# A change to a kernel

A Trainium2 kernel in raw Bass. Each change is traced through the code before it is run; then its result is given, and at the end why.

## The inputs

From the reference program:

~~~python
kernel_name = 'mk_audio_tower_d2_tok_audfeat512_r4_4fab04'
~~~

The reference program's inputs, by name, type and shape:

~~~text
x: float32 [4, 750, 128]
L0_tok_W_z: float32 [128, 128, 2]
L0_tok_b_z: float32 [128]
L0_tok_W_f: float32 [128, 128, 2]
L0_tok_b_f: float32 [128]
L0_tok_W_o: float32 [128, 128, 2]
L0_tok_b_o: float32 [128]
L0_attn_Wqk: float32 [128, 256]
L0_attn_bqk: float32 [256]
L0_attn_Wv: float32 [128, 128]
L0_attn_bv: float32 [128]
L0_attn_Wo: float32 [128, 128]
L0_attn_bo: float32 [128]
L0_attn_rotations: float32 [8, 4, 16]
L0_ffn_router_w: float32 [128, 4]
L0_ffn_router_b: float32 [4]
L0_ffn_enc_w1: float32 [4, 128, 256]
L0_ffn_enc_b1: float32 [4, 256]
L0_ffn_enc_w2: float32 [4, 256, 256]
L0_ffn_enc_b2: float32 [4, 256]
L0_ffn_enc_g: float32 [4, 256]
L0_ffn_enc_beta: float32 [4, 256]
L0_ffn_attn_in_w: float32 [4, 256, 768]
L0_ffn_attn_in_b: float32 [4, 768]
L0_ffn_attn_out_w: float32 [4, 256, 256]
L0_ffn_attn_out_b: float32 [4, 256]
L0_ffn_lstm_wi_f: float32 [4, 256, 1024]
L0_ffn_lstm_wh_f: float32 [4, 256, 1024]
L0_ffn_lstm_b_f: float32 [4, 1024]
L0_ffn_lstm_wi_b: float32 [4, 256, 1024]
L0_ffn_lstm_wh_b: float32 [4, 256, 1024]
L0_ffn_lstm_b_b: float32 [4, 1024]
L0_ffn_sig_w1: float32 [4, 512, 256]
L0_ffn_sig_b1: float32 [4, 256]
L0_ffn_sig_w2: float32 [4, 256, 256]
L0_ffn_sig_b2: float32 [4, 256]
L0_ffn_tan_w1: float32 [4, 512, 256]
L0_ffn_tan_b1: float32 [4, 256]
L0_ffn_tan_w2: float32 [4, 256, 256]
L0_ffn_tan_b2: float32 [4, 256]
L0_ffn_dec_w1: float32 [4, 256, 256]
L0_ffn_dec_b1: float32 [4, 256]
L0_ffn_dec_w2: float32 [4, 256, 128]
L0_ffn_dec_b2: float32 [4, 128]
L0_ffn_dec_g: float32 [4, 128]
L0_ffn_dec_beta: float32 [4, 128]
L1_attn_W_Q: float32 [128, 128]
L1_attn_W_K: float32 [128, 128]
L1_attn_W_V: float32 [128, 128]
L1_ffn_pos_w: float32 [128, 1, 3]
L1_ffn_pos_b: float32 [128]
L1_ffn_qkv_w: float32 [384, 128]
L1_ffn_qkv_b: float32 [384]
L1_ffn_wo_w: float32 [128, 128]
L1_ffn_wo_b: float32 [128]
~~~

## The kernel

This version passes the check below. Parts that the changes do not touch are left out, as marked.

~~~python
from contextlib import ExitStack
import concourse.bass as bass
from concourse import mybir
ALU = mybir.AluOpType
ACT = mybir.ActivationFunctionType
F32 = mybir.dt.float32
F16 = mybir.dt.float16
BF16 = mybir.dt.bfloat16
AX = mybir.AxisListType.X
P = 128
B, T, E = 4, 749, 4
D_EXPERT = 2 * P
BANK = 512
HD = 16
EPS = 1e-5
COLS_OF = ((0, BANK), (BANK, T))
QUAD = 4
TILES = -(-T // P)
# ... lines 19 to 23 left out
STACK = HD * len(Q_PARTS)
HROWS = 2 * HD
TP = TILES * P
MAX_PARTS = 2
AHEAD = 4
# ... lines 29 to 35 left out
def start_from_one(nc, sems):
    for s in sems:
        for each in s if isinstance(s, list) else (s,):
            for one in each if isinstance(each, list) else (each,):
# ... lines 40 to 44 left out
def stage_tok(nc, x, w_tok, b_tok, h_out):
    with ExitStack() as ctx:
        sems = []
        ctx.callback(end_stage, nc, sems)
        sb = lambda n, shape, dt=F32: ctx.enter_context(nc.sbuf_tensor(f"tok_{n}", shape, dt))
        def sem(n):
            sems.append(nc.alloc_semaphore(f"tok_{n}"))
            return sems[-1]
# ... lines 53 to 102 left out
        def _(dve):
            for b in range(B):
# ... lines 105 to 108 left out
                nc.vector.tensor_tensor(inp[:, k], gate[:, k, 0], fz[:, k], ALU.subtract).then_inc(step, 1)
# ... lines 110 to 115 left out
def stage_norm(nc, name, h_in, n_out, o_in=None, sum_in=None, w_o=None, cols=None, h_out=None, conv=False):
    with ExitStack() as ctx:
        sems = []
        ctx.callback(end_stage, nc, sems)
        sb = lambda n, shape, dt=F32: ctx.enter_context(nc.sbuf_tensor(f"{name}_{n}", shape, dt))
        def sem(n):
            sems.append(nc.alloc_semaphore(f"{name}_{n}"))
            return sems[-1]
# ... lines 124 to 220 left out
                    mean(b + 1)
                if norm:
                    variance(b)
        @block.scalar
        def _(act):
            if norm:
                act.wait_ge(edge_done, 1)
            def square(b):
                act.wait_ge(d_done, b + 1)
                if b >= 2:
                    act.wait_ge(var_mm, b - 1)
                nc.scalar.activation(sq[:, b % 2], d_sb[:, b % 2], ACT.Square).then_inc(sq_done, 1)
            if norm:
                square(0)
            for b in range(B if norm else 0):
                if b + 1 < B:
                    square(b + 1)
                act.wait_ge(var_mm, b + 1)
                if b >= 2:
                    act.wait_ge(ready, b - 1)
                nc.scalar.activation(r_sb[:, b % 2], v_ps[:, 0:T], ACT.Sqrt, bias=eps_sb[:]).then_inc(root_done, 1)
        @block.vector
        def _(dve):
            nc.vector.memset(avg[:], 1.0 / P)
            nc.vector.memset(eps_sb[:], EPS)
            nc.vector.memset(n_sb[:], 0.0).then_inc(edge_done, 1)
            dve.wait_ge(edge_done, 1)
            if cols is not None:
                dve.wait_ge(w_loaded, W_LOADS)
            def share(b):
                dve.wait_ge(loaded[b], LOADS)
                nc.vector.reciprocal(sum_sb[:, b], sum_sb[:, b]).then_inc(share_step, 1)
                dve.wait_ge(share_step, 2 * b + 1)
                nc.vector.tensor_tensor(o_sb[:, b], o_sb[:, b], sum_sb[:, b], ALU.mult).then_inc(share_step, 1)
            def differ(b):
                k = b % 2
                if o_in is not None:
                    dve.wait_ge(o_mm, b + 1)
                    dve.wait_ge(loaded[b], LOADS)
                    nc.vector.scalar_tensor_tensor(h_sb[:, b], o_ps[k][:, 0:T], col_sb[:, 0:1], h_sb[:, b],
                                                   ALU.add, ALU.add).then_inc(h_done, 1)
                if norm:
                    dve.wait_ge(mean_mm, b + 1)
                    if b >= 2:
                        dve.wait_ge(ready, b - 1)
                    nc.vector.tensor_tensor(d_sb[:, k], h_sb[:, b], m_ps[:, 0:T], ALU.subtract).then_inc(d_done, 1)
            if o_in is not None:
                share(0)
                share(1)
            differ(0)
            for b in range(B):
                k = b % 2
                if o_in is not None and b + 2 < B:
                    share(b + 2)
                if b + 1 < B:
                    differ(b + 1)
                if not norm:
                    continue
                dve.wait_ge(root_done, b + 1)
                nc.vector.reciprocal(r_sb[:, k], r_sb[:, k]).then_inc(r_done, 1)
                dve.wait_ge(r_done, b + 1)
                if b >= 2:
                    dve.wait_ge(n_stored[k], 16 * (b // 2))
                done = n_done if conv else ready
                nc.vector.tensor_tensor(n_sb[:, k, 1:T + 1], d_sb[:, k], r_sb[:, k], ALU.mult).then_inc(done, 1)
                if conv:
                    dve.wait_ge(n_done, b + 1)
                    nc.vector.tensor_scalar(y_sb[:, k], n_sb[:, k, 0:T], col_sb[:, 2:3], col_sb[:, 1:2],
                                            ALU.mult, ALU.add).then_inc(conv_step, 1)
                    for tap in (1, 2):
                        dve.wait_ge(conv_step, 3 * b + tap)
                        nc.vector.scalar_tensor_tensor(y_sb[:, k], n_sb[:, k, tap:T + tap], col_sb[:, 2 + tap:3 + tap],
                                                       y_sb[:, k], ALU.mult, ALU.add).then_inc(conv_step, 1)
                    dve.wait_ge(conv_step, 3 * b + 3)
                    nc.vector.tensor_tensor(y_sb[:, k], n_sb[:, k, 1:T + 1], y_sb[:, k], ALU.add).then_inc(ready, 1)
def stage_qkv(nc, name, src, w_qkv, cols, v_bias, q_parts, k_parts, v_aug, experts, heads, scale):
    KC = src.shape[1]
    F = heads * HD
    MC = F // P
    G = heads // 4
# ... lines 301 to 306 stand in the diff
        sb = lambda n, shape, dt=F32: ctx.enter_context(nc.sbuf_tensor(f"{name}_{n}", shape, dt))
        def sem(n):
            sems.append(nc.alloc_semaphore(f"{name}_{n}"))
            return sems[-1]
        w_sb = sb("w", [P, experts, KC, 3 * F])
        col_sb = sb("cols", [P, experts, 2 * MC])
        vb_sb = sb("vb", [P, experts, F])
# ... lines 314 to 321 stand in the diff
        s_loaded = [sem(f"s_loaded{k}") for k in range(2)]
        qk_mm = sem("qk_mm")
# ... lines 324 to 335 stand in the diff
        trips = B // 2
        def put_source(sp, n, i):
            bb, e = divmod(n, experts)
            sp.dma_start(s_sb[:, n % 2], src[e].rearrange("k p b t -> p k b t")[:, :, bass.ds(2 * i + bb, 1), :]
                         .rearrange("p k o t -> p k (o t)")).then_inc(s_loaded[n % 2], 16)
        @block.sync
        def _(sp):
            put_source(sp, 0, 0)
            for e in range(experts):
                sp.dma_start(w_sb[:, e], w_qkv[e].rearrange("(k p) n -> p k n", p=P)).then_inc(w_loaded[e], 16)
                sp.dma_start(col_sb[:, e], cols[e]).then_inc(w_loaded[e], 16)
                sp.dma_start(vb_sb[:, e], v_bias[e:e + 1].partition_broadcast(P)).then_inc(w_loaded[e], 16)
                if e == 0:
                    put_source(sp, 1, 0)
            def trip(i, last):
                for n in range(JOBS):
                    job = i * JOBS + n
                    bb, e = divmod(n, experts)
                    u = (2 * i + bb) * G + e * U
                    u = u if last else sp.snap(u)
                    for m in range(max(QK + 1, NT)):
                        if m < NT:
# ... lines 358 to 364 stand in the diff
                            g = 2 * (qk % MC)
# ... lines 366 to 372 stand in the diff
                        put_source(sp, n + 2 - JOBS, i + 1)
            if trips > 1:
# ... lines 375 to 383 stand in the diff
                for n in range(JOBS):
                    bb, e = divmod(n, experts)
                    job = i * JOBS + n
                    if n < experts:
                        pe.wait_ge(w_loaded[e], 48)
                    pe.wait_ge(s_loaded[n % 2], i * (16 * (JOBS // 2)) + 16 * (n // 2 + 1))
                    for m in range(max(QK, NT)):
                        if m < QK:
                            if n or m >= 2:
                                pe.wait_ge(whole_done, QK * job + m)
                            else:
                                pe.wait_ge(whole_done, QK * job + 1)
                            for lo, hi in COLS_OF:
                                for c in range(KC):
                                    mm = nc.tensor.matmul(qk_ps[m % 2][:, lo:hi], w_sb[:, e, c, m * P:(m + 1) * P],
                                                          s_sb[:, n % 2, c, lo:hi], start=(c == 0), stop=(c == KC - 1))
                            mm.then_inc(qk_mm, 1)
                        if m < NT:
                            lo, hi = TT[m]
                            if n or m >= 2:
                                pe.wait_ge(v_done, NT * job + m)
                            else:
                                pe.wait_ge(v_done, NT * job + 1)
                            for c in range(KC):
                                mm = nc.tensor.matmul(v_ps[m % 2][0:hi - lo, 0:F], s_sb[:, n % 2, c, lo:hi],
                                                      w_sb[:, e, c, 2 * F:3 * F], start=(c == 0), stop=(c == KC - 1))
                            mm.then_inc(v_mm, 1)
        @block.scalar
        def _(act):
            with act.Fori(0, trips) as i:
                for n in range(JOBS):
                    job = i * JOBS + n
                    for m in range(QK):
# ... lines 417 to 426 stand in the diff
            dve.wait_ge(ones_done, 1)
            with dve.Fori(0, trips) as i:
                for n in range(JOBS):
                    bb, e = divmod(n, experts)
                    job = i * JOBS + n
                    if n < experts:
                        dve.wait_ge(w_loaded[e], 48)
# ... lines 434 to 440 stand in the diff
                            k = m % 2
                            dve.wait_ge(qk_mm, QK * job + m + 1)
                            nc.vector.tensor_scalar(whole[:, k], qk_ps[k][:, 0:T], col_sb[:, e, m:m + 1],
                                                    scale if m < MC else 1.0, ALU.add, ALU.mult).then_inc(whole_done, 1)
# ... lines 445 to 452 stand in the diff
                        if 1 <= m <= QK:
# ... lines 454 to 460 stand in the diff
        sems = []
        ctx.callback(end_stage, nc, sems)
        sb = lambda n, shape, dt=F32: ctx.enter_context(nc.sbuf_tensor(f"enc_{n}", shape, dt))
        def sem(n):
            sems.append(nc.alloc_semaphore(f"enc_{n}"))
            return sems[-1]
        w1_sb = sb("w1", [P, E, D])
        w2_sb = sb("w2", [P, E, 2, D])
        col_sb = sb("cols", [P, E, 8])
        avg = sb("avg", [P, P])
        eps_sb = sb("eps", [P, 1])
        n_sb = sb("n", [P, B, T])
        a_sb = sb("a", [P, 2, 2, T])
        x_sb = sb("x", [P, 2, 2, T])
        sq = sb("sq", [P, 2, T])
        r_sb = sb("r", [P, T])
        h_sb = sb("h", [P, 2, 2, T])
        a_ps = [ctx.enter_context(nc.psum_tensor(f"enc_a_ps{k}", [P, 2 * BANK], F32)) for k in range(2)]
        m_ps = ctx.enter_context(nc.psum_tensor("enc_m_ps", [P, 2 * BANK], F32))
        w_loaded = [sem(f"w_loaded{e}") for e in range(E)]
        n_loaded = [sem(f"n_loaded{b}") for b in range(B)]
        const_done = sem("const_done")
        a_mm, a_out, x_mm, x_out = sem("a_mm"), sem("a_out"), sem("x_mm"), sem("x_out")
        mean_mm, var_mm = sem("mean_mm"), sem("var_mm")
        d_done, sq_done, y_done, h_done = sem("d_done"), sem("sq_done"), sem("y_done"), sem("h_done")
        root_done, r_done = sem("root_done"), sem("r_done")
        stored = [sem(f"stored{k}") for k in range(2)]
        JOBS = B * E
        block = ctx.enter_context(nc.Block())
        @block.sync
        def _(sp):
            sp.dma_start(n_sb[:, 0], n_in[:, 0]).then_inc(n_loaded[0], 16)
            for e in range(E):
                sp.dma_start(w1_sb[:, e], w1[e]).then_inc(w_loaded[e], 16)
                sp.dma_start(w2_sb[:, e], w2[e].rearrange("(k p) n -> p k n", p=P)).then_inc(w_loaded[e], 16)
                sp.dma_start(col_sb[:, e], cols[e]).then_inc(w_loaded[e], 16)
            for b in range(1, B):
                sp.dma_start(n_sb[:, b], n_in[:, b]).then_inc(n_loaded[b], 16)
            for n in range(JOBS):
                sp.wait_ge(h_done, n * 2 + 2)
                sp.dma_start(e_out[n % E].rearrange("c p b t -> p c b t")[:, :, n // E:n // E + 1]
                             .rearrange("p c o t -> p c (o t)"), h_sb[:, n % 2]).then_inc(stored[n % 2], 16)
            for k in range(2):
                sp.wait_ge(stored[k], 16 * (JOBS // 2))
        @block.tensor
        def _(pe):
            pe.wait_ge(const_done, 1)
            def first(e):
                if e < E:
                    pe.wait_ge(w_loaded[e], 48)
                if e % E == 0:
                    pe.wait_ge(n_loaded[e // E], 16)
                for m in range(2):
                    if e:
                        pe.wait_ge(x_out, (e - 1) * 2 + m + 1)
                    for lo, hi in COLS_OF:
                        mm = nc.tensor.matmul(a_ps[m][:, lo:hi], w1_sb[:, e % E, m * P:(m + 1) * P], n_sb[:, e // E, lo:hi],
                                              start=True, stop=True)
                    mm.then_inc(a_mm, 1)
            def second(e):
                for m in range(2):
                    pe.wait_ge(a_out, e * 2 + 2)
                    for lo, hi in COLS_OF:
                        for c in range(2):
                            mm = nc.tensor.matmul(a_ps[m][:, lo:hi], w2_sb[:, e % E, c, m * P:(m + 1) * P],
                                                  a_sb[:, e % 2, c, lo:hi], start=(c == 0), stop=(c == 1))
                    mm.then_inc(x_mm, 1)
            def mean(e):
                pe.wait_ge(x_out, e * 2 + 2)
                pe.wait_ge(root_done, e)
                for lo, hi in COLS_OF:
                    for c in range(2):
                        mm = nc.tensor.matmul(m_ps[:, lo:hi], avg[:], x_sb[:, e % 2, c, lo:hi], start=(c == 0), stop=(c == 1))
                mm.then_inc(mean_mm, 1)
            def variance(e):
                pe.wait_ge(sq_done, e * 2 + 2)
                for lo, hi in COLS_OF:
                    for c in range(2):
                        mm = nc.tensor.matmul(m_ps[:, lo:hi], avg[:], sq[:, c, lo:hi], start=(c == 0), stop=(c == 1))
                mm.then_inc(var_mm, 1)
            first(0)
            second(0)
            first(1)
            for e in range(JOBS):
                mean(e)
                if e + 1 < JOBS:
                    second(e + 1)
                variance(e)
                if e + 2 < JOBS:
                    first(e + 2)
        @block.scalar
        def _(act):
            act.wait_ge(const_done, 1)
            def hidden(e):
                for m in range(2):
                    act.wait_ge(a_mm, e * 2 + m + 1)
                    nc.scalar.activation(a_sb[:, e % 2, m], a_ps[m][:, 0:T], ACT.Relu, bias=col_sb[:, e % E, m:m + 1]
                                         ).then_inc(a_out, 1)
            def scaled(e):
                for m in range(2):
                    act.wait_ge(y_done, e * 2 + m + 1)
# ... lines 562 to 586 stand in the diff
            nc.vector.memset(eps_sb[:], EPS)
            nc.vector.memset(avg[:], 1.0 / D).then_inc(const_done, 1)
            for e in range(JOBS):
                dve.wait_ge(mean_mm, e + 1)
                for m in range(2):
                    nc.vector.tensor_tensor(x_sb[:, e % 2, m], x_sb[:, e % 2, m], m_ps[:, 0:T], ALU.subtract
                                            ).then_inc(d_done, 1)
                dve.wait_ge(root_done, e + 1)
                nc.vector.reciprocal(r_sb[:], r_sb[:]).then_inc(r_done, 1)
                dve.wait_ge(r_done, e + 1)
                dve.wait_ge(sq_done, e * 2 + 2)
                for m in range(2):
                    nc.vector.tensor_tensor(x_sb[:, e % 2, m], x_sb[:, e % 2, m], r_sb[:], ALU.mult).then_inc(y_done, 1)
def stage_lstm_inputs(nc, o_in, sum_in, w_o, w_i, cols, xw):
    D = D_EXPERT
    with ExitStack() as ctx:
        sems = []
        ctx.callback(end_stage, nc, sems)
        sb = lambda n, shape, dt=F32: ctx.enter_context(nc.sbuf_tensor(f"xw_{n}", shape, dt))
        def sem(n):
            sems.append(nc.alloc_semaphore(f"xw_{n}"))
            return sems[-1]
        wo_sb = sb("wo", [P, E, 2, D])
        wi_sb = sb("wi", [P, E, 2, 2, 4 * D])
        col_sb = sb("cols", [P, E, 18])
        o_sb = sb("o", [P, 2, 2, B, CT])
        sum_sb = sb("sum", [P, 2, 2, B, CT])
        a_sb = sb("a", [P, 2, 2, CW])
        x_sb = sb("x", [P, 2, 2, CT, 8, B])
        a_ps = [ctx.enter_context(nc.psum_tensor(f"xw_a_ps{k}", [P, BANK], F32)) for k in range(2)]
        x_ps = [ctx.enter_context(nc.psum_tensor(f"xw_x_ps{k}", [P, BANK], F32)) for k in range(4)]
        w_loaded = [sem(f"w_loaded{e}") for e in range(E)]
        cols_loaded = sem("cols_loaded")
        o_loaded = [sem(f"o_loaded{k}") for k in range(2)]
        share_step = sem("share_step")
        a_mm, a_out = sem("a_mm"), sem("a_out")
        x_mm = sem("x_mm")
        x_out = sem("x_out")
        stored = [sem(f"stored{k}") for k in range(2)]
        start_from_one(nc, (a_out, stored, x_out,))
        block = ctx.enter_context(nc.Block())
        trips = T // CT
        half = E // 2
        def put_o(sp, i, e):
            for c in range(2):
                for dst, src in ((o_sb, o_in), (sum_sb, sum_in)):
                    sp.dma_start(dst[:, e % 2, c], src[e].rearrange("b (c p) t -> c p b t", p=P)[c][:, :, bass.ds(i * CT, CT)]
                                 ).then_inc(o_loaded[e % 2], 16)
        @block.sync
        def _(sp):
            for e in range(E):
                sp.dma_start(col_sb[:, e], cols[e]).then_inc(cols_loaded, 16)
            put_o(sp, 0, 0)
            for e in range(E):
                sp.dma_start(wo_sb[:, e], w_o[e].rearrange("(k p) n -> p k n", p=P)).then_inc(w_loaded[e], 16)
                for d in range(2):
                    sp.dma_start(wi_sb[:, e, d], w_i[d][e].rearrange("(k p) n -> p k n", p=P)).then_inc(w_loaded[e], 16)
                if e == 0:
                    put_o(sp, 0, 1)
            def trip(i, last):
                for e in range(E):
                    job = i * E + e
                    sp.wait_ge(a_mm, job * 2 + 2)
                    if e + 2 < E:
                        put_o(sp, i, e + 2)
                    elif not last:
                        put_o(sp, i + 1, e + 2 - E)
                    for d in range(2):
                        sp.wait_ge(x_out, job * 16 + 8 * d + 8 + 1)
                        sp.dma_start(xw[d, e][:, bass.ds(i * CT, CT)].rearrange("p t g -> p (t g)"),
                                     x_sb[:, e % 2, d].rearrange("p t m b -> p (t m b)")).then_inc(stored[e % 2], 16)
            with sp.Fori(0, trips - 1) as i:
                trip(i, False)
            trip(trips - 1, True)
            for k in range(2):
                sp.wait_ge(stored[k], 32 * half * trips + 1)
        @block.tensor
        def _(pe):
            with pe.Fori(0, trips) as i:
                def attend(e):
# ... lines 667 to 691 left out
        def put_x(eng, i, e, n):
# ... lines 693 to 695 left out
            if n < 2:
                eng.wait_ge(stored[e % 2], i * (32 * half) + 32 * (e // 2) + 1)
# ... lines 698 to 719 left out
        def _(dve):
            with dve.Fori(0, trips) as i:
                def share(e):
                    dve.wait_ge(o_loaded[e % 2], i * (64 * half) + 64 * (e // 2 + 1))
# ... lines 724 to 729 left out
def stage_decode(nc, mem, n_in, h_in, w_s1, w_s2, w_t1, w_t2, w_d1, w_d2, w_r, cols, h_out):
    D = D_EXPERT
    S1, S2, T1, T2, D1, D2, GG, BETA, RB = 0, 2, 4, 6, 8, 10, 11, 12, 13
    with ExitStack() as ctx:
        sems = []
        ctx.callback(end_stage, nc, sems)
        sb = lambda n, shape, dt=F32: ctx.enter_context(nc.sbuf_tensor(f"dec_{n}", shape, dt))
        def sem(n):
            sems.append(nc.alloc_semaphore(f"dec_{n}"))
            return sems[-1]
# ... lines 740 to 784 left out
        trips = T // CT
        half = E // 2
# ... lines 787 to 827 left out
        def _(pe):
# ... lines 829 to 836 left out
            def trip(i, first_trip):
# ... lines 838 to 843 left out
                def first(e, ns):
# ... lines 845 to 847 left out
                    if 0 in ns:
                        pe.wait_ge(m_loaded[e % 2], i * (64 * half) + 64 * (e // 2 + 1))
# ... lines 850 to 908 left out
        def _(act):
# ... lines 910 to 919 left out
            def trip(i, first_trip):
# ... lines 921 to 925 left out
                def hidden(e, ns):
                    job = i * E + e
                    for n in ns:
                        act.wait_ge(u_mm, job * 4 + n + 1)
                        act.wait_ge(v_mm, job * 4 + 1)
                        at = (S1, T1)[n // 2] + n % 2
                        nc.scalar.activation(hid[:, n], u_ps[n][:, 0:CW], ACT.Relu, bias=col_sb[:, e, at:at + 1]
                                             ).then_inc(hid_out, 1)
                hidden(0, (0, 1))
                if not first_trip:
                    root(i, -1)
                hidden(0, (2, 3))
                for e in range(E):
# ... lines 939 to 947 left out
                    if e + 1 < E:
                        hidden(e + 1, (0, 1))
                    if e:
                        root(i, e - 1)
                    if e + 1 < E:
                        hidden(e + 1, (2, 3))
# ... lines 954 to 959 left out
        def _(dve):
# ... lines 961 to 965 left out
            def sub(i, e):
                dve.wait_ge(mean_mm, i * E + e + 1)
                nc.vector.tensor_tensor(x_sb[:, e % 2], x_sb[:, e % 2], m_ps[:, 0:CW], ALU.subtract).then_inc(sub_done, 1)
# ... lines 969 to 992 left out
            def trip(i, first_trip):
# ... lines 994 to 1008 left out
                for e in range(E):
                    nc.vector.tensor_tensor(log[:, e], log[:, e], top[:, 0], ALU.subtract).then_inc(soft, 1)
# ... lines 1011 to 1047 left out
def stage_retention(nc, n_in, h_in, w_q, w_k, w_v, decay, h_out):
    TT = [(lo, min(lo + P, T)) for lo in range(0, T, P)]
    NT = len(TT)
    OFF = P * (NT - 1)
    with ExitStack() as ctx:
        sems = []
        ctx.callback(end_stage, nc, sems)
        sb = lambda n, shape, dt=F32: ctx.enter_context(nc.sbuf_tensor(f"ret_{n}", shape, dt))
        def sem(n):
            sems.append(nc.alloc_semaphore(f"ret_{n}"))
            return sems[-1]
# ... lines 1059 to 1062 left out
        qk = sb("qk", [P, 2, T])
        v_sb = sb("v", [P, NT, P])
# ... lines 1065 to 1089 left out
        def _(pe):
            pe.wait_ge(w_loaded, 64)
            for b in range(B):
                pe.wait_ge(loaded[b], 32)
                for n in range(2):
                    if b:
                        pe.wait_ge(sd_done, NT * b)
# ... lines 1097 to 1099 left out
                for c, (lo, hi) in enumerate(TT):
                    if NT * b + c >= 2:
                        pe.wait_ge(v_out, NT * b + c - 1)
# ... lines 1103 to 1105 left out
                def scores(c):
                    if c >= 2:
                        pe.wait_ge(sd_done, NT * b + c - 1)
                    k0, k1 = TT[c]
                    for lo, hi in COLS_OF:
                        mm = nc.tensor.matmul(s_ps[c % 2][0:k1 - k0, lo:hi], qk[:, 1, k0:k1], qk[:, 0, lo:hi], start=True, stop=True)
# ... lines 1112 to 1114 left out
                pe.wait_ge(v_out, NT * b + NT)
                if b:
                    pe.wait_ge(ready, b)
                for c in range(NT):
                    if c + 2 < NT:
                        scores(c + 2)
                    pe.wait_ge(a_done, NT * b + c + 1)
                    k0, k1 = TT[c]
                    for lo, hi in COLS_OF:
                        mm = nc.tensor.matmul(o_ps[:, lo:hi], v_sb[0:k1 - k0, c], a_sb[0:k1 - k0, c % 2, lo:hi],
                                              start=(c == 0), stop=(c == NT - 1))
                    mm.then_inc(o_mm, 1)
        @block.scalar
        def _(act):
            for b in range(B):
                for n in range(2):
                    act.wait_ge(qk_mm, 2 * b + n + 1)
                    nc.scalar.copy(qk[:, n], s_ps[n][:, 0:T]).then_inc(qk_out, 1)
                for c, (k0, k1) in enumerate(TT):
                    act.wait_ge(sd_done, NT * b + c + 1)
                    if NT * b + c >= 2:
                        act.wait_ge(a_done, NT * b + c - 1)
                    nc.scalar.activation(sg[0:k1 - k0, c % 2], sd[0:k1 - k0, c % 2], ACT.Sigmoid).then_inc(sg_done, 1)
        @block.vector
        def _(dve):
            for b in range(B):
                for c, (lo, hi) in enumerate(TT):
                    dve.wait_ge(v_mm, NT * b + c + 1)
                    if b and c == 0:
                        dve.wait_ge(o_mm, NT * b)
                    nc.vector.tensor_copy(v_sb[0:hi - lo, c], v_ps[c % 2][0:hi - lo, 0:P]).then_inc(v_out, 1)
                def weighted(c):
                    k0, k1 = TT[c]
                    dve.wait_ge(s_mm, NT * b + c + 1)
                    if NT * b + c >= 2:
                        dve.wait_ge(a_done, NT * b + c - 1)
# ... lines 1151 to 1154 left out
                for c in range(NT):
                    if c + 1 < NT:
                        weighted(c + 1)
                    k0, k1 = TT[c]
                    dve.wait_ge(sg_done, NT * b + c + 1)
                    if NT * b + c >= 2:
                        dve.wait_ge(o_mm, NT * b + c - 1)
                    nc.vector.tensor_tensor(a_sb[0:k1 - k0, c % 2], sd[0:k1 - k0, c % 2], sg[0:k1 - k0, c % 2], ALU.mult
                                            ).then_inc(a_done, 1)
                dve.wait_ge(o_mm, NT * b + NT)
                nc.vector.tensor_tensor(h_sb[:, b], h_sb[:, b], o_ps[:, 0:T], ALU.add).then_inc(ready, 1)
def stage_softmax_attention(nc, name, q_parts, k_parts, v_aug, o_out, sum_out, units):
    with ExitStack() as ctx:
        sems = []
        ctx.callback(end_stage, nc, sems)
        sb = lambda n, shape, dt=F32: ctx.enter_context(nc.sbuf_tensor(f"{name}_{n}", shape, dt))
        def sem(n):
            sems.append(nc.alloc_semaphore(f"{name}_{n}"))
            return sems[-1]
# ... lines 1174 to 1176 left out
        v_sb = sb("v", [P, AHEAD, TILES, P])
# ... lines 1178 to 1193 left out
        part_done = sem("part_done")
# ... lines 1195 to 1201 left out
        def put_unit(sp, k, u):
            for parts, src, dst in ((Q_PARTS, q_parts, q_sb), (K_PARTS, k_parts, k_sb)):
                for slot, part in enumerate(parts):
                    sp.dma_start(dst[slot * HD:(slot + 1) * HD, k, :, 0:T],
                                 src[bass.ds(u, 1), part].rearrange("o (h r) t -> r (o h) t", r=HD)
                                 ).then_inc(loaded[k], 16)
            sp.dma_start(v_sb[:, k, 0:TILES - 1], v_aug[bass.ds(u, 1), 0:(TILES - 1) * P].rearrange("o (c p) n -> p (o c) n", p=P)
                         ).then_inc(loaded[k], 16)
            sp.dma_start(v_sb[0:K_SIZE[-1], k, TILES - 1], v_aug[bass.ds(u, 1), (TILES - 1) * P:T].rearrange("o p n -> (o p) n")
                         ).then_inc(loaded[k], 16)
        LOADS = 16 * (2 * len(Q_PARTS) + 2)
        def put_sums(sp, k, u):
            for h in range(QUAD):
                for row, out in ((HROWS * h, o_out), (HROWS * h + HD, sum_out)):
                    sp.dma_start(out[bass.ds(u, 1), h * HD:(h + 1) * HD].rearrange("o r t -> (o r) t"),
                                 u_sb[row:row + HD, k]).then_inc(stored[k], 16)
        STORES = 16 * 2 * QUAD
        def put_rows(sp, k):
            for block32 in range(4):
                for part in range(MAX_PARTS):
                    sp.dma_start(q_sb[STACK + part:STACK + part + 1, k].rearrange("p h (t x) -> p (h t) x", t=TILES)
                                 [:, :, 32 * block32:32 * block32 + 32],
                                 max_rows[32 * block32:32 * block32 + N, part]).then_inc(rows_loaded, 16)
        ROW_LOADS = 16 * 4 * MAX_PARTS
        block = ctx.enter_context(nc.Block())
        trips = units // AHEAD
# ... lines 1228 to 1273 left out
        def _(pe):
# ... lines 1275 to 1282 left out
            def weigh(k, c, part):
                lo, hi = PARTS[part]
                at = lo + (BANK - HALVES[1][0]) * (part // 2)
                for h in range(QUAD):
                    mm = nc.tensor.matmul(u_ps[HROWS * h:HROWS * (h + 1), at:at + hi - lo],
                                          v_sb[0:K_SIZE[c], k, c, HROWS * h:HROWS * (h + 1)],
                                          probT[0:K_SIZE[c], c % 3, h, lo:hi], start=(c == 0 and part % 2 == 0),
                                          stop=(c == TILES - 1 and part % 2 == 1))
                mm.then_inc(summed, 1)
            def unit(i, k, first, last):
                u = AHEAD * i + k
                g0 = N * u
                for n in range(N):
# ... lines 1296 to 1305 left out
                    key_tile, part = (n - 1) // QUAD - 1, (n - 1) % QUAD
                    if not (very_first and key_tile < 0):
                        if part == 0:
                            pe.wait_ge(exp_done, g0 + QUAD * c)
                        if key_tile == 0 and part % 2 == 0 and not very_first:
                            pe.wait_ge(u_copied, 2 * u - 1 + part // 2)
                        weigh(k if key_tile >= 0 else (k - 1) % AHEAD, key_tile % TILES, part)
# ... lines 1313 to 1325 left out
            for part in range(len(PARTS)):
                weigh(AHEAD - 1, TILES - 1, part)
# ... lines 1328 to 1343 left out
        def _(dve):
# ... lines 1345 to 1347 left out
            def maximum(u, n, where):
                t = n % TILES
                dve.wait_ge(logit_ready, N * u + n + 1)
                if n == 0:
                    dve.wait_ge(part_done, 2 * u)
                nc.vector.tensor_reduce(negmax[0:K_SIZE[t], n:n + 1], where[0:K_SIZE[t], 0:T], AX, ALU.max, negate=True
                                        ).then_inc(max_ready, 1)
            def turn_maxima(u):
                dve.wait_ge(max_ready, N * (u + 1))
                nc.vector.tensor_copy(max_parts[:, 0, 0:N], negmax[:]).then_inc(part_done, 1)
                dve.wait_ge(part_done, 2 * u + 1)
                nc.vector.tensor_tensor(max_parts[:, 1, 0:N], negmax[:], max_parts[:, 0, 0:N], ALU.subtract
                                        ).then_inc(part_done, 1)
                dve.wait_ge(part_done, 2 * u + 2)
# ... lines 1362 to 1364 left out
            def copy_sums(i, k, first, half):
                u = AHEAD * i + k
                lo, hi = HALVES[half]
                dve.wait_ge(summed, len(PARTS) * TILES * (u + 1) - 2 + 2 * half)
                if half == 0 and not (first and k < 2):
                    dve.wait_ge(stored[k % 2], STORES * ((AHEAD // 2) * i + k // 2))
                nc.vector.tensor_copy(u_sb[:, k % 2, lo:hi], u_ps[:, BANK * half:BANK * half + hi - lo]).then_inc(u_copied, 1)
# ... lines 1372 to 1390 left out
            for half in range(2):
                copy_sums(trips - 1, AHEAD - 1, False, half)
def stage_topk_attention(nc, name, q_parts, k_parts, v_aug, o_out, sum_out, ident, units):
    with ExitStack() as ctx:
        sems = []
        ctx.callback(end_stage, nc, sems)
        sb = lambda n, shape, dt=F32: ctx.enter_context(nc.sbuf_tensor(f"{name}_{n}", shape, dt))
        def sem(n):
            sems.append(nc.alloc_semaphore(f"{name}_{n}"))
            return sems[-1]
        q_sb = sb("q", [STACK, 2, QUAD, T], BF16)
        k_sb = sb("k", [STACK, 2, QUAD, T], BF16)
        v_sb = sb("v", [P, 2, TILES, P])
# ... lines 1404 to 1433 left out
        def put_stack(sp, k, u):
            for parts, src, dst in ((Q_PARTS, q_parts, q_sb), (K_PARTS, k_parts, k_sb)):
                for slot, part in enumerate(parts):
                    sp.dma_start(dst[slot * HD:(slot + 1) * HD, k],
                                 src[bass.ds(u, 1), part].rearrange("o (h r) t -> r (o h) t", r=HD)
                                 ).then_inc(qkv_loaded[k], 16)
            sp.dma_start(v_sb[:, k, 0:TILES - 1], v_aug[bass.ds(u, 1), 0:(TILES - 1) * P].rearrange("o (c p) n -> p (o c) n", p=P)
                         ).then_inc(qkv_loaded[k], 16)
            sp.dma_start(v_sb[0:K_SIZE[-1], k, TILES - 1], v_aug[bass.ds(u, 1), (TILES - 1) * P:T].rearrange("o p n -> (o p) n")
                         ).then_inc(qkv_loaded[k], 16)
        LOADS = 16 * (2 * len(Q_PARTS) + 2)
        def put_out(sp, k, u):
            for h in range(QUAD):
                for row, out in ((2 * HD * h, o_out), (2 * HD * h + HD, sum_out)):
                    sp.dma_start(out[bass.ds(u, 1), h * HD:(h + 1) * HD].rearrange("o r t -> (o r) t"),
                                 u_sb[row:row + HD, k]).then_inc(o_stored[k], 16)
# ... lines 1450 to 1470 left out
        def _(pe):
            pe.wait_ge(const_loaded, 16)
            with pe.Fori(0, pairs) as i:
# ... lines 1474 to 1485 left out
                def turn(n):
                    pe.wait_ge(sel_done, base + n + 1)
                    for half in range(2):
                        if n >= 1:
                            pe.wait_ge(t_copied[half], base + n)
                        for c in range(3 * half, 3 * half + 3):
                            mm = nc.tensor.transpose(t_ps[half][0:K_SIZE[c], (c - 3 * half) * P:(c - 3 * half + 1) * P],
                                                     prob[:, n % 2, c * P:c * P + K_SIZE[c]], id_sb[:])
                        mm.then_inc(t_ready[half], 1)
                def weigh(m):
                    k, t = divmod(m, TILES)
                    for half in range(2):
                        pe.wait_ge(t_copied[half], base + QUAD * (m + 1))
                    if m >= 1:
                        pe.wait_ge(u_copied, ubase + m)
                    for c in range(TILES):
                        for h in range(QUAD):
                            mm = nc.tensor.matmul(u_ps[32 * h:32 * h + 32, (m % 4) * P:(m % 4 + 1) * P],
                                                  v_sb[0:K_SIZE[c], k, c, 32 * h:32 * h + 32],
# ... lines 1505 to 1517 left out
                for half in range(2):
                    pe.wait_ge(t_copied[half], base + N)
                pe.wait_ge(u_copied, ubase + 2 * TILES)
        @block.gpsimd
        def _(pool):
            with pool.Fori(0, pairs) as i:
                N = 2 * TPU
                base = i * N
                for n in range(N):
                    pool.wait_ge(exp_left_done, base + n + 1)
                    pool.wait_ge(exp_done, base + n + 1)
                    if n >= 2:
                        for half in range(2):
                            pool.wait_ge(t_ready[half], base + n - 1)
                    nc.gpsimd.tensor_tensor(prob[:, n % 2], expo[:, n % 2], expo_left[:, n % 2], ALU.subtract).then_inc(sel_done, 1)
        @block.scalar
        def _(act):
            with act.Fori(0, pairs) as i:
                N = 2 * TPU
                base, ubase = i * N, i * (2 * TILES)
                def copy_halves(n):
# ... lines 1539 to 1542 left out
                    nc.scalar.activation(probT[:, t % 2, h, 0:3].rearrange("p c q -> p (c q)"), t_ps[0][:, 0:HALF],
                                         ACT.Copy).then_inc(t_copied[0], 1)
                    act.wait_ge(t_ready[1], base + n + 1)
                    nc.scalar.activation(probT[:, t % 2, h, 3:5].rearrange("p c q -> p (c q)"), t_ps[1][:, 0:2 * P], ACT.Copy)
                    nc.scalar.activation(probT[0:K_SIZE[5], t % 2, h, 5], t_ps[1][0:K_SIZE[5], 2 * P:3 * P], ACT.Copy
# ... lines 1548 to 1608 left out
def stage_lstm(nc, wh, xw, mem, trips=T // S):
    with ExitStack() as ctx:
        sems = []
        ctx.callback(end_stage, nc, sems)
        sb = lambda name, shape, dt=F32: ctx.enter_context(nc.sbuf_tensor(name, shape, dt))
        def sem(name):
            sems.append(nc.alloc_semaphore(name))
            return sems[-1]
# ... lines 1617 to 1715 left out
        def _(act):
            for n in range(2 * E):
# ... lines 1718 to 1720 left out
                nc.scalar.activation(w_hi[:, d, e], w_raw[:, n], ACT.Copy, scale=w_inv[:, 0:1]).then_inc(hi_done, 1)
# ... lines 1722 to 1731 left out
        def _(dve):
# ... lines 1733 to 1746 left out
            for n in range(2 * E):
                d, e = n // E, n % E
                dve.wait_ge(hi_done, n + 1)
                nc.vector.scalar_tensor_tensor(w_lo[:, d, e], w_raw[:, n], w_inv[:, 0:1], w_hi[:, d, e], ALU.mult, ALU.subtract).then_inc(split_done, 1)
            for d in range(D):
                nc.vector.memset(h_parts[:, d], 0.0).then_inc(h_lo_done[d], 1)
            with dve.Fori(0, trips) as i:
                for j in range(S):
                    k = 0 if j < PIECES[0][1] else 1
                    for d in range(D):
# ... lines 1757 to 1786 left out
                        nc.vector.tensor_tensor(lo, h_now, hi, ALU.subtract).then_inc(h_lo_done[d], 1)
def audio_tower(nc, a, out):
    def scratch(name, shape, dt=F32):
        return nc.dram_tensor(f"scratch_{name}", list(shape), dt, kind="Internal").ap()
    def attention(name, src, w, cols, v_bias, experts, heads, scale, top_k=False):
        units = experts * B * heads // QUAD
        q = scratch(f"{name}_q", (units, 3, QUAD * HD, T), BF16)
        k = scratch(f"{name}_k", (units, 3, QUAD * HD, T), BF16)
        v = scratch(f"{name}_v", (units, T, P))
        o = scratch(f"{name}_o", (units, QUAD * HD, T))
        sums = scratch(f"{name}_sums", (units, QUAD * HD, T))
# ... lines 1798 to 1881 left out
~~~

## The check

Each version is built for the chip and then run in the instruction-level simulator with its race detector on. The run must end, and the outputs must be finite and agree with the reference within bounds. A version can fail by a data race, a semaphore race, a deadlock, NaN or inf, wrong values, a read of memory that it has not written, or a refusal by the build. The simulator fills memory that was never written with NaN and refuses most reads of bytes that still belong to an earlier tile. The race detector takes semaphore waits and drains, with what follows from them, as order. Queue order serves between TensorE's matmuls and transposes, except in the row-tile case below; on another engine it does not order a compute instruction's write after an earlier compute instruction's read, whatever the distance. It also counts as data races, when nothing orders them, two engines on one PSUM bank and 32-partition quadrant, reads included; two matmuls from different row tiles of one tiling mode into one bank and quadrant; and two Pool instructions in which different Q7 cores both read or both write the same 16 partitions, the cores being counted from each operand's start partition. A wait on an engine's compute instruction covers its earlier compute instructions. Most reads of SBUF or PSUM bytes last written under another tensor's name are refused, padding included.

## Change 1, to the kernel above

~~~diff
--- before.py
+++ after.py
@@ -301,6 +301,7 @@
     TT = [(lo, min(lo + P, T)) for lo in range(0, T, P)]
     NT = len(TT)
     U = B * G
+    QK = 2 * MC
     with ExitStack() as ctx:
         sems = []
         ctx.callback(end_stage, nc, sems)
@@ -314,8 +315,8 @@
         s_sb = sb("s", [P, 2, KC, T])
         whole = sb("whole", [P, 2, T])
         rest = sb("rest", [P, 2, T])
-        part = sb("part", [P, 2, 3, T], BF16)
-        v_sb = sb("v", [P, 2, G, 4, 2 * HD])
+        part = sb("part", [P, QK, 3, T], BF16)
+        v_sb = sb("v", [P, NT, G, 4, 2 * HD])
         qk_ps = [ctx.enter_context(nc.psum_tensor(f"{name}_qk_ps{k}", [P, 2 * BANK], F32)) for k in range(2)]
         v_ps = [ctx.enter_context(nc.psum_tensor(f"{name}_v_ps{k}", [P, BANK], F32)) for k in range(2)]
         w_loaded = [sem(f"w_loaded{e}") for e in range(experts)]
@@ -324,12 +325,11 @@
         whole_done = sem("whole_done")
         part_done = [sem(f"part{p}_done") for p in range(3)]
         rest_done = sem("rest_done")
-        part_stored = [sem(f"part_stored{k}") for k in range(2)]
+        part_stored = [sem(f"part_stored{m}") for m in range(QK)]
         v_mm = sem("v_mm")
         v_done = sem("v_done")
-        v_stored = [sem(f"v_stored{k}") for k in range(2)]
+        v_stored = [sem(f"v_stored{m}") for m in range(NT)]
         ones_done = sem("ones_done")
-        QK = 2 * MC
         start_from_one(nc, (part_stored, v_done, v_stored, whole_done,))
         block = ctx.enter_context(nc.Block())
         JOBS = 2 * experts
@@ -358,7 +358,7 @@
                             lo, hi = TT[m]
                             sp.wait_ge(v_done, NT * job + m + 2)
                             sp.dma_start(v_aug[bass.ds(u, G), lo:hi].rearrange("g t n -> t g n"),
-                                         v_sb[0:hi - lo, m % 2].rearrange("p g h d -> p g (h d)")).then_inc(v_stored[m % 2], 16)
+                                         v_sb[0:hi - lo, m].rearrange("p g h d -> p g (h d)")).then_inc(v_stored[m], 16)
                         if 1 <= m <= QK:
                             qk = m - 1
                             dst = q_parts if qk < MC else k_parts
@@ -366,7 +366,7 @@
                             sp.wait_ge(part_done[2], QK * job + qk + 1)
                             for half in range(2):
                                 sp.dma_start(dst[bass.ds(u + g + half, 1)].rearrange("o s r t -> r (o s) t"),
-                                               part[half * 64:half * 64 + 64, qk % 2]).then_inc(part_stored[qk % 2], 16)
+                                               part[half * 64:half * 64 + 64, qk]).then_inc(part_stored[qk], 16)
                     if n + 2 < JOBS:
                         put_source(sp, n + 2, i)
                     elif not last:
@@ -375,9 +375,10 @@
                 with sp.Fori(0, trips - 1) as i:
                     trip(i, False)
             trip(trips - 1, True)
-            for k in range(2):
-                sp.wait_ge(part_stored[k], 32 * (QK // 2) * JOBS * trips + 1)
-                sp.wait_ge(v_stored[k], 16 * (NT // 2) * JOBS * trips + 1)
+            for each in part_stored:
+                sp.wait_ge(each, 32 * JOBS * trips)
+            for each in v_stored:
+                sp.wait_ge(each, 16 * JOBS * trips)
         @block.tensor
         def _(pe):
             with pe.Fori(0, trips) as i:
@@ -417,10 +418,10 @@
                         count = QK * job + m + 1
                         k = m % 2
                         act.wait_ge(whole_done, count + 1)
-                        act.wait_ge(part_stored[k], 32 * ((QK // 2) * job + m // 2) + 1)
-                        nc.scalar.activation(part[:, k, 0], whole[:, k], ACT.Copy).then_inc(part_done[0], 1)
+                        act.wait_ge(part_stored[m], job * 32 + 1)
+                        nc.scalar.activation(part[:, m, 0], whole[:, k], ACT.Copy).then_inc(part_done[0], 1)
                         act.wait_ge(rest_done, count)
-                        nc.scalar.activation(part[:, k, 1], rest[:, k], ACT.Copy).then_inc(part_done[1], 1)
+                        nc.scalar.activation(part[:, m, 1], rest[:, k], ACT.Copy).then_inc(part_done[1], 1)
         @block.vector
         def _(dve):
             nc.vector.memset(v_sb[:], 1.0).then_inc(ones_done, 1)
@@ -434,7 +435,7 @@
                     def last_part(m):
                         k = m % 2
                         dve.wait_ge(part_done[1], QK * job + m + 1)
-                        nc.vector.tensor_tensor(part[:, k, 2], rest[:, k], part[:, k, 1], ALU.subtract
+                        nc.vector.tensor_tensor(part[:, m, 2], rest[:, k], part[:, m, 1], ALU.subtract
                                                 ).then_inc(part_done[2], 1)
                     for m in range(max(QK, NT)):
                         if m < QK:
@@ -445,8 +446,8 @@
                         if m < NT:
                             lo, hi = TT[m]
                             dve.wait_ge(v_mm, NT * job + m + 1)
-                            dve.wait_ge(v_stored[m % 2], 16 * ((NT // 2) * job + m // 2) + 1)
-                            nc.vector.tensor_tensor(v_sb[0:hi - lo, m % 2, :, :, 0:HD],
+                            dve.wait_ge(v_stored[m], job * 16 + 1)
+                            nc.vector.tensor_tensor(v_sb[0:hi - lo, m, :, :, 0:HD],
                                                     v_ps[m % 2][0:hi - lo, 0:F].rearrange("p (g h d) -> p g h d", g=G, h=4),
                                                     vb_sb[0:hi - lo, e].rearrange("p (g h d) -> p g h d", g=G, h=4), ALU.add
                                                     ).then_inc(v_done, 1)
@@ -454,7 +455,7 @@
                             last_part(m - 1)
                         if m < QK:
                             dve.wait_ge(part_done[0], QK * job + m + 1)
-                            nc.vector.tensor_tensor(rest[:, k], whole[:, k], part[:, k, 0], ALU.subtract).then_inc(rest_done, 1)
+                            nc.vector.tensor_tensor(rest[:, k], whole[:, k], part[:, m, 0], ALU.subtract).then_inc(rest_done, 1)
 def stage_encode(nc, n_in, w1, w2, cols, e_out):
     D = D_EXPERT
     with ExitStack() as ctx:
@@ -562,25 +563,30 @@
                     act.wait_ge(stored[e % 2], 16 * (e // 2))
                     nc.scalar.activation(h_sb[:, e % 2, m], x_sb[:, e % 2, m], ACT.Identity, bias=col_sb[:, e % E, 6 + m:7 + m],
                                          scale=col_sb[:, e % E, 4 + m:5 + m]).then_inc(h_done, 1)
-            hidden(0)
-            for e in range(JOBS):
+            def evacuate(e):
                 for m in range(2):
                     act.wait_ge(x_mm, e * 2 + m + 1)
                     if e >= 2:
                         act.wait_ge(h_done, (e - 1) * 2)
                     nc.scalar.activation(x_sb[:, e % 2, m], a_ps[m][:, 0:T], ACT.Identity, bias=col_sb[:, e % E, 2 + m:3 + m]
                                          ).then_inc(x_out, 1)
-                if e + 1 < JOBS:
-                    hidden(e + 1)
+            hidden(0)
+            evacuate(0)
+            hidden(1)
+            for e in range(JOBS):
                 for m in range(2):
                     act.wait_ge(d_done, e * 2 + m + 1)
                     act.wait_ge(var_mm, e)
                     nc.scalar.activation(sq[:, m], x_sb[:, e % 2, m], ACT.Square).then_inc(sq_done, 1)
                 if e:
                     scaled(e - 1)
+                if e + 1 < JOBS:
+                    evacuate(e + 1)
                 act.wait_ge(var_mm, e + 1)
                 act.wait_ge(y_done, e * 2)
                 nc.scalar.activation(r_sb[:], m_ps[:, 0:T], ACT.Sqrt, bias=eps_sb[:]).then_inc(root_done, 1)
+                if e + 2 < JOBS:
+                    hidden(e + 2)
             scaled(JOBS - 1)
         @block.vector
         def _(dve):
~~~

### Trace

1. The hunks in order.
- `QK = 2 * MC` moves above the allocations.
- `part` goes from 2 slots to QK, and `v_sb` from 2 slots to NT = 6.
- `part_stored` becomes QK semaphores and `v_stored` becomes NT. Both are still in `start_from_one`.
- The SP stores read slots `m` and `qk` and increment semaphores of the same index.
- The closing SP waits become `32 * JOBS * trips` and `16 * JOBS * trips`, without `+ 1`.
- ACT writes `part[:, m, 0/1]` after `part_stored[m] >= job * 32 + 1`.
- DVE's `last_part`, the `v_sb` write and the `rest` subtraction take slot `m`.
- In `stage_encode`, ACT gains `evacuate`, placed before the square root, and `hidden` moves two jobs ahead.

2. Space. With heads = 16, MC = 2 and QK = 4, `part` grows from 8988 to 17976 bytes a partition. `v_sb` grows from 4096 to 12288. With four experts and KC = 2, `w` takes 24576, `s` 11984, and `whole` and `rest` 5992 each. With `vb` at 4096, the sum is about 83 KB, far below the roughly 208 KiB the Trainium skill's SBUF page gives as usable. PSUM is unchanged.

3. Do the new per-slot counts match? `part_stored[m]` starts at 1, and each job adds two DMAs of 16. Before job 0 the wait is 1, before job 1 it is 33, and before job 5 it is 161 = 1 + 5*32. The stores of this job into slot m wait on `part_done[2]`, which depends on this ACT write, so no newer increment can fill the count. For `v_stored[m]` there is one DMA per job, with waits 1, 17, 33. The store of job j waits for `v_done >= NT*job + m + 2`, that is, past this DVE write. Both match.

4. Who writes the new slots first? `memset(v_sb[:], 1.0)` covers all six slots, and DVE waits `ones_done`. The DMA reads after `v_done`, so the ones columns are initialised in every slot. `part[:, m, 0]` and `[:, m, 1]` come from ACT and `[:, m, 2]` from DVE. SP reads after `part_done[2]` reaches QK*job + qk + 1, which follows `part_done[1]` and, through `rest_done`, `part_done[0]`. Nothing is read unwritten.

5. The old two-slot waits also ordered other buffers. Does `rest[:, k]` lose protection? `last_part(m - 2)` on DVE reads `rest[:, k]`; two steps later DVE overwrites it. Formerly ACT's wait for the store of part m-2 implied that read had finished. The present DVE order is: whole(m-1), v(m-1), last_part(m-2), rest(m-1), whole(m), v(m), last_part(m-1), rest(m). rest(m) waits `part_done[0] >= QK*job + m + 1`. The ACT copy behind that count waited `whole_done >= count + 1`, which with the initial 1 is whole(m). whole(m) was issued after last_part(m-2), and a wait on a compute instruction covers earlier compute instructions on its engine. For m = 2 of job 0: last_part(0), whole(2), `whole_done` = 4, ACT copy, `part_done[0]` = 3, then rest(2). Ordered.

6. Is ACT's read of `rest[:, k]` at m-2 finished before rest(m)? `last_part(m-2)` waits `part_done[1]` for m-2, so it is.

7. Is `whole[:, k]` safe? Its readers at m-2 are ACT's copy and DVE's rest(m-2). `last_part(m-2)` in iteration m-1 waits `part_done[1]`, which ACT issues after `rest_done` for m-2. Both readers finish before whole(m). At a job boundary with QK = 4, `last_part(3)` runs at m = 4 and covers slots 2 and 3. With QK = 2, `last_part(1)` runs at m = 2. This closes too.

8. Is the next job's ACT write over `part[:, m, :]` ordered after DVE's reads of parts 0 and 1? The store increment follows SP's wait on `part_done[2]`, whose DVE instruction follows both reads. ACT waits on the store. The DVE write of part 2 follows `part_done[1]`, hence that ACT wait.

9. The closing waits. The final value of `part_stored[m]` is 1 + 32*JOBS*trips, and the wait asks for one less. With experts = 4, JOBS = 8 and trips = 2, the final value is 513 and the wait is 512. If either last DMA were missing, the value would be 497, below 512, so with increments of 16 only the last completion meets the wait. `v_stored` ends at 257 against 256, with 241 before the last DMA. The skill's DMA page warns that a real DMA posts its 16 as separate engine increments, so on silicon one engine could still be outstanding. Whether the simulator splits them is not printed, nor is `end_stage`. This remains the weak point of the change, as a possible race at the stage end.

10. Encode startup. PE runs first(0), second(0), first(1). ACT's hidden(0) gives `a_out` 2; second(0) gives `x_mm` 2; evacuate(0) gives `x_out` 2; first(1) needs `x_out` 1 and 2 and gives `a_mm` 4; hidden(1) gives `a_out` 4. PE's mean(0) needs `x_out` 2. second(1) needs `a_out` 4, already reachable. Square(0) gives `sq_done` 2; evacuate(1) needs `x_mm` 4; variance(0) gives `var_mm` 1; the root gives `root_done` 1; first(2) needs `x_out` 4; hidden(2) needs `a_mm` 6. No cycle forms.

11. Encode middle, e = 7. Square(7) needs `d_done` 16; scaled(6) needs `y_done` 14, which DVE reached before subtracting job 7. evacuate(8) needs `x_mm` 18, from second(8), which needs `a_out` 18, given by hidden(8) in trip 6. It also needs `h_done` 14, which scaled(6) just gave. variance(7) stands behind second(8) on PE, and the root behind evacuate(8) on ACT, in agreement. first(9) needs `x_out` 18 and hidden(9) follows. At e = 14 evacuate(15) is issued and hidden stops; at e = 15 neither runs, then scaled(15).

12. Encode hazards. evacuate(8) overwrites `x_sb[:, 0]`: scaled(6) is covered by `h_done`, DVE's multiply by `y_done`, and the PE mean by the `mean_mm`/`d_done` chain. variance reads `sq`, not `x_sb`. hidden(9) writes `a_sb[:, 1]`, last read by second(7), which `a_mm` of first(9) covers. The `a_ps` writes of second follow `a_out`, and those of first follow `x_out`. `m_ps` keeps its `root_done`, `sq_done` and `d_done` chain. `r_sb` is protected by `y_done >= 2e`.

13. Weighing. The encode reordering closes, and the lost indirect protection of `rest` is supplied by `whole_done`. The riskiest new access is rest(m) over last_part(m-2), closed by `act.wait_ge(whole_done, count + 1)`. The only doubt is the dropped `+ 1`, which does no harm with increments of 16. A pass is forecast, with a semaphore or data race at the stage end as the alternative.

Verdict before the run: it passes the check (chance of passing: 75 in 100).

### Result

The version failed with a semaphore race.

~~~text
SemaphoreRace: SP (I-473) waits for semaphore $109 att0p_part_stored0 >= 128, which can be met part-way through SP (I-456) (incremented it to 113), SP (I-457) (incremented it to 129): on hardware the wait may pass before all of it has landed.
~~~

## Trying a fix

Step 9 found it: the semaphores start at 1. Here `32 * JOBS * trips` is 128, while I-457 ends `att0p_part_stored0` at 129, from I-456's 113. Fifteen of I-457's sixteen increments suffice. Both closing waits, `v_stored`'s included, need `+ 1` back; step 13 wrongly dismissed this.

~~~diff
--- before.py
+++ after.py
@@ -377,7 +377,7 @@
             trip(trips - 1, True)
             for each in part_stored:
-                sp.wait_ge(each, 32 * JOBS * trips)
+                sp.wait_ge(each, 32 * JOBS * trips + 1)
             for each in v_stored:
-                sp.wait_ge(each, 16 * JOBS * trips)
+                sp.wait_ge(each, 16 * JOBS * trips + 1)
         @block.tensor
         def _(pe):
~~~

The waits become 129 and, for `v_stored`, 65 in this stage: exactly the final values, so every increment is needed and none is missing. Space and order elsewhere stay unchanged. The remaining risk is a fault in the reordered `stage_encode` that the first message hid; its `x_out`, `a_out`, `h_done` and `var_mm` chains close when recounted. A pass is likely. Chance of passing: 93 in 100.

The patched version passed the check.

The pass confirms that the exact totals clear the reported wait and that nothing in the `stage_encode` reordering then fails this check; the patched version was not run on a chip. The patch cures the fault: SP now waits for the whole last store, and nothing of the change is given up. The `v_stored` line was mended by the same arithmetic, but no run tested it alone.

## Why change 1 failed

The deciding rule is in the Trainium skill's DMA page, and the message agrees with it: engines finish independently, each posts its own +1, and only the full increment means that all data has landed. Before the change, the `+ 1` in both closing waits made them ask for the exact final counts.

On a chip SP could leave the stage with one engine's share of the last store still in flight to `q_parts` or `k_parts`. A later reader could then take stale bytes, unless the unprinted `end_stage` holds it back. The page settles that the wait guarantees too little; actual damage is possible, not run.

The trace in hindsight. Step 9 found the place and kept it as a possible race, but its sentence "with increments of 16 only the last completion meets the wait" is false. That treats a DMA increment as one atomic jump. The same step cited the skill's warning about separate engine increments, but left it as "Whether the simulator splits them is not printed". Step 13 then repeats the error when it says that the dropped `+ 1` "does no harm with increments of 16".

The printed code shows the pattern. The old waits read `32 * (QK // 2) * JOBS * trips + 1`, and `stage_lstm_inputs`, which also calls `start_from_one`, ends with `32 * half * trips + 1`. `stage_encode` asks for `16 * (JOBS // 2)` on a `stored` with no printed start from one.

The numbers 513 and 257 assumed four experts; the stage that failed is smaller, with the same shortfall of one. Steps 3, 10 and 11 hold, and the patched version keeps the encode reordering.

To carry over. When a change rewrites a wait on a DMA semaphore, add the start value to the full increments of every transfer that the wait must cover, and wait for that total. A threshold even one short can be met by part of the last DMA's 16.
